# A change to a kernel

A Trainium2 kernel in raw Bass. Each change is traced through the code before it is run; then its result is given, and at the end why.

## The inputs

The reference program's inputs, by name, type and shape:

~~~text
x: float32 [3125, 128]
src: int32 [100000]
dst: int32 [100000]
edge_attr_64: float32 [100000, 64]
L0_gnn_W_self1: float32 [128, 128]
L0_gnn_W_neigh1: float32 [128, 128]
L0_gnn_b1: float32 [128]
L0_gnn_W_self2: float32 [128, 128]
L0_gnn_W_neigh2: float32 [128, 128]
L0_gnn_b2: float32 [128]
L1_gnn_W1: float32 [320, 128]
L1_gnn_b1: float32 [128]
L1_gnn_W2: float32 [128, 128]
L1_gnn_b2: float32 [128]
L1_gnn_Wn: float32 [128, 128]
L1_gnn_bn: float32 [128]
L1_gnn_gamma: float32 [128]
L1_gnn_beta: float32 [128]
L2_gnn_W: float32 [128, 128]
L2_gnn_b: float32 [128]
L2_gnn_gamma: float32 [128]
L2_gnn_beta: float32 [128]
L3_gnn_W: float32 [128, 128]
L3_gnn_b: float32 [128]
L3_gnn_gamma: float32 [128]
L3_gnn_beta: float32 [128]
L3_gnn_gin_eps: float32 [1]
~~~

## The kernel

This version passes the check below. Parts that the changes do not touch are left out, as marked.

~~~python
from contextlib import ExitStack
import concourse.bass as bass
from concourse import mybir
F32 = mybir.dt.float32
BF16 = mybir.dt.bfloat16
I32 = mybir.dt.int32
I16 = mybir.dt.int16
ALU = mybir.AluOpType
ACT = mybir.ActivationFunctionType
P = 128
N = 3125
E = 100000
# ... lines 13 to 39 left out
def build(nc, t, out, x1_d, xa_d, xb_d, table_d):
    ctx = ExitStack()
    with ctx:
        def sb(name, shape, dt):
            return ctx.enter_context(nc.sbuf_tensor(name, shape, dt))
        def sem(name):
            return ctx.enter_context(nc.semaphore(name))
# ... lines 47 to 72 left out
        off = sb("off", [P, 8], F32)
        general = sb("general", [1, 1], I32)
# ... lines 75 to 111 left out
        w_e = [arena[:, 9024 + 128 * u:9152 + 128 * u] for u in range(2)]
        oh_e = [arena[:, 9280 + 96 * v:9376 + 96 * v].rearrange("p (j w) -> p j w", j=J)
                for v in range(SLOTS)]
        res = [arena[:, a:a + 512].rearrange("p (j d) -> p j d", d=D) for a in (8000, 8512)]
        x1 = {c: arena[:, 1600 + 512 * u:1600 + 512 * u + CHUNKS[c][1] * D].rearrange("p (k d) -> p k d", d=D)
              for u, c in enumerate((0, 2, 4, 1, 3, 5, 6))}
        def third(a):
            return a[:, :, :].rearrange("p s j -> p (s j)")[:, 0:CH * D].rearrange("p (j d) -> p j d", d=D)
        node3 = [node[:, 0:CH, :], node[:, CH:2 * CH, :], third(drel)]
        res3 = res + [third(src_idx).bitcast(F32)]
        agg_all = arena[:, 4800:8000]
        room = adj[:, :, :].rearrange("p k n -> p (k n)").bitcast(F32)
        g_hot = room[:, 0:NP]
        g_iota = room[:, NP:2 * NP]
        g_agg = room[:, 2 * NP:3 * NP]
        g_x = room[:, 3 * NP:4 * NP].rearrange("p (k d) -> p k d", d=D)
        g0 = 4 * NP
        g_rows, g_rows_b, g_ones, g_z, g_h, g_msg, g_e_t = (room[:, g0 + D * q:g0 + D * (q + 1)] for q in range(7))
        g_e = room[:, g0 + 7 * D:g0 + 7 * D + R]
        g1 = g0 + 8 * D
        g_src, g_dst = (room[:, g1 + q:g1 + q + 1].bitcast(I32) for q in range(2))
        g_dst_f = room[:, g1 + 2:g1 + 3]
        ps = ctx.enter_context(nc.psum_tensor("ps", [P, 8, 512], F32))
        phase_ends = sem("phase_ends")
        loads = [sem(f"loads{i}") for i in range(10)]
        v_own = sem("v_own")
        g_own = sem("g_own")
        prep_ready = sem("prep_ready")
        prep_t = sem("prep_t")
        prep_out = sem("prep_out")
        oh_ready = sem("oh_ready")
        oh_used = sem("oh_used")
        cnt_ready = sem("cnt_ready")
        adj_written = sem("adj_written")
        lin_base = {0: 0, 1: NC, 2: 3 * NC}
        zero_ready = sem("zero_ready")
        deg_ready = sem("deg_ready")
        agg_ready = sem("agg_ready")
        self_ready = sem("self_ready")
        agg_out = sem("agg_out")
        self_out = sem("self_out")
        lin_ready = sem("lin_ready")
        lin_used = sem("lin_used")
        var_ready = sem("var_ready")
        std_ready = sem("std_ready")
        hi_ready = sem("hi_ready")
        res_ready = sem("res_ready")
        mid_ready = sem("mid_ready")
        low_ready = sem("low_ready")
        proj_t = sem("proj_t")
        proj_ts = sem("proj_ts")
        proj_ready = sem("proj_ready")
        proj_out = sem("proj_out")
        stored = [[sem(f"stored{h}_{u}") for u in range(2)] for h in range(2)]
        ec_loaded = [sem(f"ec_loaded{v}") for v in range(SLOTS)]
        ec_onehot = [sem(f"ec_onehot{v}") for v in range(SLOTS)]
        ec_used = [sem(f"ec_used{v}") for v in range(SLOTS)]
        w_loaded = [sem(f"w_loaded{v}") for v in range(SLOTS)]
        oh_e_ready = [sem(f"oh_e_ready{v}") for v in range(SLOTS)]
        ect_out = [sem(f"ect_out{v}") for v in range(SLOTS)]
        z_ready = [sem(f"z_ready{v}") for v in range(SLOTS)]
        z_sum = [sem(f"z_sum{v}") for v in range(SLOTS)]
        zt_ready = [sem(f"zt_ready{v}") for v in range(SLOTS)]
        h_ready = [sem(f"h_ready{v}") for v in range(SLOTS)]
        m_ready = [sem(f"m_ready{v}") for v in range(SLOTS)]
        m_sum = [sem(f"m_sum{v}") for v in range(SLOTS)]
        msg_ready = [sem(f"msg_ready{v}") for v in range(SLOTS)]
        win_ready = [sem(f"win_ready{v}") for v in range(SLOTS)]
        win_added = [sem(f"win_added{v}") for v in range(SLOTS)]
        g_loaded = [sem(f"g_loaded{v}") for v in range(SLOTS)]
        idx_ready = [sem(f"idx_ready{v}") for v in range(SLOTS)]
        gather_mark = sem("gather_mark")
        relu_done = sem("relu_done")
        wt_ready = sem("wt_ready")
        eps_ready = sem("eps_ready")
        gin_ready = sem("gin_ready")
        gin_out = sem("gin_out")
        bn_loaded = sem("bn_loaded")
        update_loaded = sem("update_loaded")
        x1_loaded = [sem(f"x1_loaded{u}") for u in range(2)]
        norm_ready = sem("norm_ready")
        normed = sem("normed")
        xb_ready = sem("xb_ready")
        xs_ready = sem("xs_ready")
        bn_relu = sem("bn_relu")
        fin_ready = sem("fin_ready")
        out_ready = sem("out_ready")
        twice_ready = sem("twice_ready")
        out_stored = sem("out_stored")
        off_ready = sem("off_ready")
        off_t = sem("off_t")
        general_ready = sem("general_ready")
        tile_pe, tile_act, tile_dve = sem("tile_pe"), sem("tile_act"), sem("tile_dve")
        scan_ends = sem("scan_ends")
        gx_ready = sem("gx_ready")
        table_stored = sem("table_stored")
        tile_loaded = [sem(f"tile_loaded{s}") for s in range(SCANS)]
        rows_gathered = [sem(f"rows_gathered{s}") for s in range(SCANS)]
        dst_ready = sem("dst_ready")
        hot_ready = sem("hot_ready")
        hot_used = sem("hot_used")
        block = ctx.enter_context(nc.Block())
        def phase_end(eng, n):
            eng.drain().then_inc(phase_ends, 1)
            eng.wait_ge(phase_ends, 5 * n)
        def passed(eng, sems, i, v, back=0, by=1):
            w = v - back
            n = by * (i + 1) if w >= 0 else by * i
            if not (isinstance(n, int) and n == 0):
                eng.wait_ge(sems[w % SLOTS], n)
        def at(i, v):
            return (i, v) if v in range(SLOTS) else (i + v // SLOTS, v % SLOTS)
        def bases(eng, regs, i, v0=0):
            eng.load(regs, base_row[0:1, bass.ds(SLOTS * i + v0, SLOTS)])
            return [eng.snap(r, min_val=0, max_val=N - 1) for r in regs]
        def unit_block(i, v):
            return GRP * (v % 2) + 2 * i + v // 2
        def unit(q):
            return 2 * (q // 4) + q % 2
        def a_bases(eng, regs, i):
            eng.load(regs, base_a[0:1, bass.ds(8 * i, 8)])
            return [eng.snap(r, min_val=0, max_val=N - 1) for r in regs]
        STEPS5 = [(n, h, *CHUNKS[c]) for n, (h, c) in enumerate((h, c) for h in range(2) for c in range(NC))]
        def x1_t(n):
            return arena[:, 8000 + 512 * (n % 2):8512 + 512 * (n % 2)]
        def proj(n):
            return arena[:, 2752 + 512 * (n % 2):3264 + 512 * (n % 2)]
        def stores(h, u):
            return [n for n, hh, _, _ in STEPS5 if hh == h and n % 2 == u]
        class Count:
            def __init__(self, eng, s):
                self.eng, self.s, self.n = eng, s, 0
            def add(self, inst):
                self.n += 1
                inst.then_inc(self.s, 1)
            def wait(self):
                self.eng.wait_ge(self.s, self.n)
        def over(b, nt):
            return b[:, :].rearrange("p (a d) -> p a d", a=1).broadcast_to([P, nt, D])
        def x1_wait(eng, c):
            eng.wait_ge(x1_loaded[c > 0], 16 if c == 0 else 16 * (NC - 1))
        def bcast(v, n=P):
            return v.rearrange("(a d) -> a d", a=1).broadcast_to([n, v.shape[0]])
        def row(v):
            return v.rearrange("(a d) -> a d", a=1)
        def col(v):
            return v.rearrange("(d a) -> d a", a=1)
        ONES, X, H, MLP, X2, X3 = range(SCANS)
        def scan_end(eng, n):
            eng.drain().then_inc(scan_ends, 1)
            eng.wait_ge(scan_ends, 5 * n)
        def scan(eng, s, tile, before=None, after=None):
            if before is not None:
                before()
            scan_end(eng, 2 * s + 1)
            tile(s, 0, P, True, False)
            with eng.Fori(1, ET - 1) as i:
                tile(s, i, P, False, False)
            tile(s, ET - 1, ETAIL, False, True)
            if after is not None:
                after()
            scan_end(eng, 2 * s + 2)
        def loaded(s):
            return 16 * (3 if s == MLP else 2)
        def is_general(eng):
            eng.wait_ge(general_ready, 1)
            r = eng.alloc_register(f"general_{eng.engine.name}")
            eng.load([r], general[0:1, 0:1])
# ... lines 280 to 426 left out
        def _(pool):
# ... lines 428 to 431 left out
            g.wait()
# ... lines 433 to 502 left out
        def _(pe):
# ... lines 504 to 621 left out
            pe.transpose(ps[0:1, 7, P:2 * P], off[:, 0:1], ident_f[:, :]).then_inc(off_t, 1)
# ... lines 623 to 719 left out
            def update(c):
                if c >= 4:
                    pe.wait_ge(lin_used, 2 * NC + c - 3)
                for j in range(CHUNKS[c][1]):
                    k = CHUNKS[c][0] + j
                    o = ps[:, 2 + c % 4, j * D:(j + 1) * D]
                    pe.matmul(o, agg_all[:, k * P:(k + 1) * P], w_a[:, :], start=True, stop=False)
# ... lines 727 to 779 left out
            for g, (k0, nt) in enumerate(PAIR):
# ... lines 781 to 783 left out
                for j in range(nt):
# ... lines 785 to 788 left out
                    last = pe.matmul(o, agg_all[:, k * P:(k + 1) * P], ident_f[:, :], start=False, stop=True)
                last.then_inc(fin_ready, 1)
        @block.scalar
        def _(act):
# ... lines 793 to 968 left out
            def gin_chunk(c, k0, nt):
                act.wait_ge(gin_ready, c + 1)
                act.activation(agg_all[:, k0 * P:(k0 + nt) * P], ps[:, 4, 0:nt * P], ACT.Identity,
# ... lines 972 to 975 left out
            for k0, nt in PAIR:
                act.activation(agg_all[:, k0 * P:(k0 + nt) * P], agg_all[:, k0 * P:(k0 + nt) * P], ACT.Relu,
# ... lines 978 to 981 left out
        def _(dve):
# ... lines 983 to 985 left out
            own.add(dve.memset(off[:, :], 0.0))
# ... lines 987 to 995 left out
            own.wait()
# ... lines 997 to 1000 left out
            for c, x, y in ((4, 1, 0), (6, 0, 1)):
                own.add(dve.tensor_tensor(off[0:GRP, c:c + 2], firsts[:, :, x], firsts[:, :, y], ALU.subtract))
            own.add(dve.tensor_copy(p_lo[0:GRP, :], lo_i[0:GRP, :]))
            own.wait()
            dve.scalar_tensor_tensor(out=p_comb[0:GRP, :], in0=hi_i[0:GRP, :], scalar=float(WIN_A),
                                     in1=p_rel[0:GRP, :], op0=ALU.mult, op1=ALU.add).then_inc(prep_ready, 1)
            own.add(dve.tensor_reduce(off[0:GRP, 1:2], p_rel[0:GRP, :], mybir.AxisListType.X, ALU.max))
            own.add(dve.tensor_reduce(off[0:GRP, 2:3], p_rel[0:GRP, :], mybir.AxisListType.X, ALU.min))
            own.add(dve.tensor_scalar(off[0:GRP, 4:6], off[0:GRP, 4:6], float(WIN - WIN_A), None, ALU.subtract))
            own.wait()
            own.add(dve.tensor_scalar(off[0:GRP, 1:2], off[0:GRP, 1:2], WIN_A - 1.0, None, ALU.subtract))
            own.add(dve.tensor_scalar(off[0:GRP, 2:3], off[0:GRP, 2:3], -1.0, None, ALU.mult))
            dve.memset(words(0, 3), 0)
            dve.wait_ge(prep_t, 8)
            own.wait()
            dve.memset(words(20, 22), 0)
            dve.wait_ge(prep_out, 8)
            for a in (comb, drel):
                dve.memset(a[:, NB - 1, 0:DUP // P], -1.0)
                dve.memset(a[0:DUP % P, NB - 1, DUP // P:DUP // P + 1], -1.0)
            phase_end(dve, 1)
            def onehots(i, v):
                s = unit_block(i, v)
                dve.wait_ge(oh_used, 4 * i + v + 1)
                dve.tensor_tensor(oh_src[v], iota_j, lo_h[:, bass.ds(s, 1), :].broadcast_to([P, P, J]), ALU.is_equal)
                for j in range(J):
                    last = dve.tensor_scalar(oh_dst[v][:, j, :], iota_c, comb[:, bass.ds(s, 1), j], None, ALU.is_equal)
                last.then_inc(oh_ready, 1)
            with dve.Fori(0, GRP // 2) as i:
                for v in range(4):
                    onehots(i, v)
            phase_end(dve, 2)
            def split(call, scale=None):
                def low(c):
                    k0, nt = CHUNKS[c]
                    dve.wait_ge(mid_ready, call * NC + c + 1)
                    dve.tensor_tensor(parts[2][:, k0:k0 + nt, :], res[c % 2][:, 0:nt, :], parts[1][:, k0:k0 + nt, :],
                                      ALU.subtract).then_inc(low_ready, 1)
                for c, (k0, nt) in enumerate(CHUNKS):
                    dve.wait_ge(hi_ready, call * NC + c + 1)
                    if c >= 2:
                        dve.wait_ge(low_ready, call * NC + c - 1)
                    if scale is None:
                        last = dve.tensor_tensor(res[c % 2][:, 0:nt, :], xn[:, k0:k0 + nt, :],
                                                 parts[0][:, k0:k0 + nt, :], ALU.subtract)
                    else:
                        for j in range(nt):
                            last = dve.scalar_tensor_tensor(out=res[c % 2][:, j, :], in0=xn[:, k0 + j, :],
                                                            scalar=scale[:, k0 + j:k0 + j + 1], in1=parts[0][:, k0 + j, :],
                                                            op0=ALU.mult, op1=ALU.subtract)
                    last.then_inc(res_ready, 1)
                    if c:
                        low(c - 1)
                low(NC - 1)
            roots = [0]
            def layernorm(src, dst, nt, done=None):
                for j in range(nt):
                    own.add(dve.bn_stats(stats[:, j, :], src[:, j, :]))
                own.wait()
                for j in range(nt):
                    last = dve.bn_aggr(mv[:, j, :], stats[:, j, :])
                last.then_inc(var_ready, 1)
                roots[0] += 1
                dve.wait_ge(std_ready, roots[0])
                own.add(dve.reciprocal(rstd[:, 0:nt], std[:, 0:nt]))
                own.wait()
                for j in range(nt):
                    last = dve.tensor_scalar(dst[:, j, :], src[:, j, :], mv[:, j, 0:1], rstd[:, j:j + 1],
                                             ALU.subtract, ALU.mult)
                    if done is None or j < nt - 1:
                        own.add(last)
                if done is not None:
                    last.then_inc(done, 1)
                own.wait()
            def affine(a, nt):
                for op, b in ((ALU.mult, gamma_b), (ALU.add, beta_b)):
                    own.add(dve.tensor_tensor(a[:, 0:nt, :], a[:, 0:nt, :], over(b, nt), op))
                    own.wait()
            dve.wait_ge(loads[3], 32)
            split(0)
            dve.wait_ge(deg_ready, 1)
            own.add(dve.tensor_reduce(off[:, 3:4], ps[:, 7, 0:NT], mybir.AxisListType.X, ALU.max))
            own.wait()
            own.add(dve.tensor_scalar(off[:, 3:4], off[:, 3:4], 255.0, None, ALU.subtract))
            own.wait()
            dve.tensor_reduce(off[:, 0:1], off[:, 1:8], mybir.AxisListType.X, ALU.max).then_inc(off_ready, 1)
# ... lines 1087 to 1093 stand in the diff
                dve.wait_ge(dst_ready, s * ET + i + 1)
                if not (s == 0 and first):
                    dve.wait_ge(hot_used, s * ET + i)
                dve.tensor_scalar(g_hot[0:n, :], g_iota[0:n, :], g_dst_f[0:n, 0:1], None, ALU.is_equal
                                  ).then_inc(hot_ready, 1)
                if s == MLP:
                    dve.wait_ge(tile_pe, 4 * i + 2)
                    dve.wait_ge(rows_gathered[s], 32 * (i + 1))
                    for q, rows in enumerate((g_rows, g_rows_b)):
                        z = ps[0:n, 7, D:2 * D] if q == 0 else g_z[0:n, :]
                        if q:
                            dve.wait_ge(tile_dve, 3 * i + 1)
                        dve.tensor_tensor(g_z[0:n, :], z, rows[0:n, :], ALU.add).then_inc(tile_dve, 1)
                    dve.wait_ge(tile_pe, 4 * i + 4)
                    dve.tensor_tensor(g_msg[0:n, :], ps[0:n, 7, 3 * D:4 * D], bias_b[0:n, :], ALU.add
                                      ).then_inc(tile_dve, 1)
            def sums_out(s):
                def leave():
                    dve.wait_ge(hot_used, (s + 1) * ET)
                    dst = agg_all if s == MLP else g_agg
                    for c, (k0, nt) in enumerate(CHUNKS):
                        dve.tensor_copy(dst[:, k0 * P:(k0 + nt) * P], ps[:, c, 0:nt * P])
                return leave
            flag = is_general(dve)
            with dve.If_ne(flag, 0):
                dve.memset(g_ones, 1.0)
                scan(dve, ONES, scan_tile, after=sums_out(ONES))
                scan(dve, X, scan_tile, after=sums_out(X))
            own.add(dve.tensor_scalar(inv_deg[:, :], ps[:, 7, 0:NT], 1.0, None, ALU.max))
            dve.tensor_scalar(dinv[:, :], ps[:, 7, 0:NT], 1.0, None, ALU.add).then_inc(deg_ready, 1)
            own.wait()
            own.add(dve.reciprocal(inv_deg[:, :], inv_deg[:, :]))
            dve.wait_ge(deg_ready, 3)
            dve.reciprocal(dinv[:, :], std_deg[:, :])
            def bank(b, nt):
                return ps[:, b, 0:nt * D].rearrange("p (j d) -> p j d", d=D)
            def combine(call, c):
                k0, nt = CHUNKS[c]
                n = call * NC + c
                half = node[:, CH * (c % 2):CH * (c % 2) + nt, :]
                dve.wait_ge(agg_ready, n + 1)
                dve.wait_ge(lin_ready, n)
                dve.tensor_copy(agg_t[:, 0:nt * P], ps[:, c % 2, 0:nt * P]).then_inc(agg_out, 1)
                dve.wait_ge(lin_ready, n + 1)
                own.add(dve.tensor_tensor(half, bank(3, nt), over(bias_b, nt), ALU.add))
                own.wait()
                for j in range(nt):
                    last = dve.scalar_tensor_tensor(out=half[:, j, :], in0=ps[:, 4, j * D:(j + 1) * D],
                                                    scalar=inv_deg[:, k0 + j:k0 + j + 1], in1=half[:, j, :],
                                                    op0=ALU.mult, op1=ALU.add)
                last.then_inc(lin_used, 1)
                dve.wait_ge(lin_used, n + 1)
            def chunks_of(g):
                return [c for c in (2 * g, 2 * g + 1) if c < NC]
            for g in range(len(PAIR)):
                dve.wait_ge(relu_done, g)
                for c in chunks_of(g):
                    combine(0, c)
            phase_end(dve, 3)
            split(1)
            with dve.If_ne(flag, 0):
                scan(dve, H, scan_tile, after=sums_out(H))
            dve.wait_ge(loads[3], 64)
            for g, (k0, nt) in enumerate(PAIR):
                for c in chunks_of(g):
                    combine(1, c)
                own.add(dve.tensor_tensor(node[:, 0:nt, :], node[:, 0:nt, :], xn[:, k0:k0 + nt, :], ALU.add))
                own.wait()
                layernorm(node, xn[:, k0:k0 + nt, :], nt)
            phase_end(dve, 4)
            def gather_index(i, v, first=False):
                if not first:
                    dve.wait_ge(g_loaded[v], 64 * i)
                dve.tensor_copy(idx[:, v, :], src_idx[:, bass.ds(SLOTS * i + v, 1), :].rearrange("p a j -> p (a j)")
                                ).then_inc(idx_ready[v], 1)
            for v in range(SLOTS):
                gather_index(0, v, first=True)
            for n, h, k0, nt in STEPS5:
                dve.wait_ge(proj_ready, n + 1)
                if n >= 2:
                    hh = STEPS5[n - 2][1]
                    dve.wait_ge(stored[hh][n % 2], 16 * (1 + stores(hh, n % 2).index(n - 2)))
                dve.tensor_copy(proj(n)[:, 0:nt * D], ps[:, 2 + n % 2, 0:nt * D]).then_inc(proj_out, 1)
            phase_end(dve, 5)
            dve.wait_ge(loads[6], 80)
            base_regs = [dve.alloc_register(f"dve_base{v}") for v in range(SLOTS)]
            def block_start(i, v):
                passed(dve, ec_used, i, v, back=2)
                dve.wait_ge(win_ready[v], i)
                rel = drel[:, bass.ds(SLOTS * i + v, 1), :].rearrange("p a j -> p j a").broadcast_to([P, J, WIN])
                w = win_i[:, :].rearrange("p (a w) -> p a w", a=1).broadcast_to([P, J, WIN])
                dve.tensor_tensor(ec[v % 2][:, :, R:KE], w, rel, ALU.is_equal).then_inc(ec_onehot[v], 1)
                dve.tensor_tensor(oh_e[v], w, rel, ALU.is_equal).then_inc(oh_e_ready[v], 1)
            def add_gathered(i, v):
                passed(dve, z_ready, i, v)
                passed(dve, g_loaded, i, v, by=64)
                dve.tensor_tensor(z_e[v], ps[:, 2 + v % 2, :], z_e[v], ALU.add).then_inc(z_sum[v], 1)
            def add_bias(i, v):
                passed(dve, m_ready, i, v)
                passed(dve, win_ready, i, v, back=2)
                dve.tensor_tensor(msg[v % 2].rearrange("p (j d) -> p j d", d=D), bank(5 + v % 2, J), over(bias_b, J),
                                  ALU.add).then_inc(m_sum[v], 1)
            def add_window(i, v, b):
                passed(dve, win_ready, i, v)
                passed(dve, win_added, i, v, back=1)
                dve.tensor_tensor(agg_all[:, bass.ds(b, WIN)], ps[:, 7, 0:WIN], agg_all[:, bass.ds(b, WIN)], ALU.add
                                  ).then_inc(win_added[v], 1)
            def step(i, v, b=None, left=3, first=False):
                if left >= 1:
                    add_gathered(*at(i, v + 1))
                if b is not None:
                    add_window(*at(i, v - 1), b)
                if left >= 3:
                    if not first:
                        gather_index(*at(i, v + 3))
                    block_start(*at(i, v + 3))
                add_bias(i, v)
            with dve.If_ne(flag, 0):
                scan(dve, MLP, scan_tile, after=sums_out(MLP))
            with dve.Else():
                for v in range(3):
                    block_start(0, v)
                own.add(dve.memset(agg_all, 0.0))
                own.wait()
                add_gathered(0, 0)
                step(0, 0, first=True)
                with dve.Fori(0, NB // SLOTS - 1) as i:
                    b = bases(dve, base_regs, i)
                    for v in range(1, SLOTS + 1):
                        step(*at(i, v), b[v - 1])
                b = bases(dve, base_regs, NB // SLOTS - 1)
                for v in range(1, SLOTS):
                    step(NB // SLOTS - 1, v, b[v - 1], left=SLOTS - 1 - v)
                add_window(NB // SLOTS - 1, SLOTS - 1, b[SLOTS - 1])
            phase_end(dve, 6)
            asked = {}
            def statistics(c, o):
                nt = CHUNKS[c][1]
                for j in range(nt):
                    own.add(dve.bn_stats(stats[:, o + j, :], node3[c % 3][:, j, :]))
                own.wait()
                for j in range(nt):
                    last = dve.bn_aggr(mv[:, o + j, :], stats[:, o + j, :])
                last.then_inc(var_ready, 1)
                roots[0] += 1
                asked[c, o] = roots[0]
            def factors(c, o):
                k0, nt = CHUNKS[c]
                dve.wait_ge(std_ready, asked[c, o])
                own.add(dve.reciprocal(rstd[:, o:o + nt], std[:, o:o + nt]))
                own.wait()
                last = dve.scalar_tensor_tensor(out=nbias[:, o:o + nt], in0=mv[:, o:o + nt, 0], scalar=-1.0,
                                                in1=rstd[:, o:o + nt], op0=ALU.mult, op1=ALU.mult)
                if o:
                    own.add(last)
                    dve.tensor_tensor(scaled[:, 0:nt], rstd[:, o:o + nt], dinv[:, k0:k0 + nt], ALU.mult)
                    own.wait()
                    last = dve.tensor_tensor(scaled[:, CH:CH + nt], nbias[:, o:o + nt], dinv[:, k0:k0 + nt], ALU.mult)
                last.then_inc(norm_ready, 1)
            def residual(c):
                nt = CHUNKS[c][1]
                x1_wait(dve, c)
                dve.wait_ge(lin_ready, 2 * NC + c + 1)
                if c >= 3:
                    dve.wait_ge(hi_ready, 2 * NC + c - 2)
                dve.scalar_tensor_tensor(out=node3[c % 3][:, 0:nt, :], in0=bank(2 + c % 4, nt), scalar=0.0,
                                         in1=x1[c], op0=ALU.max, op1=ALU.add).then_inc(lin_used, 1)
                dve.wait_ge(lin_used, 2 * NC + c + 1)
                statistics(c, 0)
            def residual_2(c):
                nt = CHUNKS[c][1]
                dve.wait_ge(normed, c + 1)
                dve.wait_ge(xb_ready, c + 1)
                for op, b in ((ALU.mult, over(gamma_b, nt)), (ALU.add, x1[c])):
                    own.add(dve.tensor_tensor(node3[c % 3][:, 0:nt, :], node3[c % 3][:, 0:nt, :], b, op))
                    own.wait()
                statistics(c, CH)
            def less_hi(c):
                k0, nt = CHUNKS[c]
                dve.wait_ge(hi_ready, 2 * NC + c + 1)
                dve.tensor_tensor(res3[c % 3][:, 0:nt, :], res3[c % 3][:, 0:nt, :], parts[0][:, k0:k0 + nt, :],
                                  ALU.subtract).then_inc(res_ready, 1)
            def less_mid(c):
                k0, nt = CHUNKS[c]
                dve.wait_ge(mid_ready, 2 * NC + c + 1)
                dve.tensor_tensor(parts[2][:, k0:k0 + nt, :], res3[c % 3][:, 0:nt, :], parts[1][:, k0:k0 + nt, :],
                                  ALU.subtract).then_inc(low_ready, 1)
            for n in range(NC + 3):
                for stage, c in ((residual, n), (residual_2, n - 1), (factors, n), (less_hi, n - 2),
                                 (factors, n - 1), (less_mid, n - 3)):
                    if c not in range(NC):
                        continue
                    if stage is factors:
                        factors(c, 0 if c == n else CH)
                    else:
                        stage(c)
            def scaled_rows():
                for k in range(NT):
                    last = dve.tensor_scalar(g_x[:, k, :], xn[:, k, :], dinv[:, k:k + 1], None, ALU.mult)
                last.then_inc(gx_ready, 1)
            with dve.If_ne(flag, 0):
                scan(dve, X2, scan_tile, before=scaled_rows, after=sums_out(X2))
            def add_self(call, c, read, n_read):
                nt = CHUNKS[c][1]
                n = call * NC + c
                dve.wait_ge(agg_ready, n + 1)
                dve.wait_ge(read, n_read + c)
# ... lines 1301 to 1313 left out
            def gcn_norms(c, nt):
# ... lines 1315 to 1320 left out
                own.wait()
# ... lines 1322 to 1338 left out
            def zt_stats(c):
# ... lines 1340 to 1342 left out
                own.add(dve.bn_stats(stats[:, c, :], agg_all[:, k0 * P:k0 * P + w]))
# ... lines 1344 to 1346 left out
            own.wait()
# ... lines 1348 to 1351 left out
            own.wait()
            own.add(dve.tensor_tensor(cols[:, 5:6], rstd[:, 0:1], cols[:, 1:2], ALU.mult))
            own.wait()
            own.add(dve.tensor_tensor(rstd[:, 1:2], cols[:, 5:6], mv[:, 0, 0:1], ALU.mult))
            own.wait()
# ... lines 1357 to 1386 left out
~~~

## The check

Each version is built for the chip and then run in the instruction-level simulator with its race detector on. The run must end, and the outputs must be finite and agree with the reference within bounds. A version can fail by a data race, a semaphore race, a deadlock, NaN or inf, wrong values, a read of memory that it has not written, or a refusal by the build. The simulator fills memory that was never written with NaN and refuses most reads of bytes that still belong to an earlier tile. The race detector takes semaphore waits and drains, with what follows from them, as order. Queue order serves between TensorE's matmuls and transposes, except in the row-tile case below; on another engine it does not order a compute instruction's write after an earlier compute instruction's read, whatever the distance. It also counts as data races, when nothing orders them, two engines on one PSUM bank and 32-partition quadrant, reads included; two matmuls from different row tiles of one tiling mode into one bank and quadrant; and two Pool instructions in which different Q7 cores both read or both write the same 16 partitions, the cores being counted from each operand's start partition. A wait on an engine's compute instruction covers its earlier compute instructions. Most reads of SBUF or PSUM bytes last written under another tensor's name are refused, padding included.

## Change 1, to the kernel above

~~~diff
--- before.py
+++ after.py
@@ -1087,7 +1087,7 @@
             dve.wait_ge(off_t, 1)
             own.add(dve.tensor_reduce(off[0:1, 3:4], ps[0:1, 7, P:2 * P], mybir.AxisListType.X, ALU.max))
             own.wait()
-            dve.tensor_scalar(general[:, :], off[0:1, 3:4], 0.0, None, ALU.is_gt).then_inc(general_ready, 1)
+            dve.tensor_scalar(general[:, :], off[0:1, 3:4], -1e9, None, ALU.is_gt).then_inc(general_ready, 1)
             def scan_tile(s, i, n, first, last):
                 dve.wait_ge(tile_loaded[s], loaded(s) * (i + 1))
                 dve.tensor_copy(g_dst_f[0:n, :], g_dst[0:n, :]).then_inc(dst_ready, 1)
~~~

### Trace

1. The single hunk changes the immediate in the `dve.tensor_scalar` that writes `general[:, :]`: 0.0 becomes -1e9 under `ALU.is_gt`. It touches `off[0:1, 3:4]` (read), `general` ([1, 1] int32, written) and `general_ready` (still +1). No shape, semaphore count or bank moves.

2. Legality of the operand. An instruction immediate is fp32, as the Trainium skill states in its page on DVE scalar operands, and -1e9 is representable. Input and output stay one element in SBUF, partition 0 on both sides, and the comparison still gives 0 or 1 for int32. Nothing here is new to the build.

3. What value is compared? `dve.memset(off[:, :], 0.0)` fills all eight columns. Column 3 becomes a degree maximum minus 255; columns 1 and 2 hold window excesses; 4:8 hold differences of `firsts`, 4:6 of them less `WIN - WIN_A`. `off[:, 0:1]` takes the maximum of 1:8, PE transposes it to `ps[0:1, 7, P:2 * P]`, and a second maximum goes to `off[0:1, 3:4]`. On partitions not overwritten by `off[0:GRP, ...]`, columns 1, 2 and 4:8 stay 0. Indices below 100000 keep everything far above -1e9. Old result: 1 only where some excess was positive. New result: 1 for every input.

4. Do all engines agree on the branch? `is_general` does `eng.wait_ge(general_ready, 1)` and then `eng.load([r], general[0:1, 0:1])`. Each engine using it reads the same word after the same increment, so no engine takes Else while another takes If through this edit. The wait is attached to the write's completion.

5. What does flag = 1 select on DVE? Scans ONES, X, H, MLP, X2 and X3 run here; for MLP the windowed Else is skipped. `scan_tile` is thus exercised on data formerly sent the fast way. Is it a restricted fallback? It compares `g_dst_f` with `g_iota` per 128-edge tile, with tail `ETAIL`, and relies on no window or sorted degree bound. It is the general method, so ordinary edges are within its domain.

6. Counts in a scan. E = 100000 fits 781 full tiles and a tail of 32, so ET = 782 if ET is the ceiling. First tile: `dst_ready` ≥ s·782 + 1, and no `hot_used` wait when s = 0. Tile 1: `hot_used` ≥ 1. Tile 781 of scan 0: `hot_used` ≥ 781, then `leave` needs 782. Scan X starts with `hot_used` ≥ 782, consistent. In MLP, `tile_dve` rises by 3 per tile: the q = 1 add waits for 3i + 1, the q = 0 add just before it. `tile_pe` goes 4i + 2, then 4i + 4. These agree internally; PE's increments are left out.

7. Could skipping Else starve a later DVE wait? Else holds increments of `ec_onehot`, `z_sum`, `m_sum`, `win_added` and `idx_ready`. Later code after `phase_end(dve, 6)` waits on `std_ready`, `lin_ready`, `normed`, `x1_loaded`, `hi_ready` and the like, none of these. The four initial `gather_index` calls increment `idx_ready` outside the branch; their consumers are in left-out lines.

8. Could the scan buffers collide with live data? `room` overlays `adj`, and the scan writes `g_hot`, `g_msg` and others there. Each scan opens with `scan_end(eng, 2 * s + 1)`: a drain, an increment and a wait for 5·n from the engines. X writes `room` after this barrier and closes with another. The exception is `dve.memset(g_ones, 1.0)` before the ONES barrier; adjacency writes precede `phase_end(dve, 2)`, and engines reach that barrier together. Whether a fast aggregation reads `adj` under flag = 1 is in left-out lines.

9. Does `agg_all` still get values for PE's `update`? `sums_out(MLP)` copies seven chunks `ps[:, c, 0:nt * P]` to `agg_all` after `hot_used` ≥ 4·782, covering all NT blocks, in place of the memset and window additions. For degree, `inv_deg` reads `ps[:, 7, 0:NT]` after scan X. The printed scan code on DVE touches bank 7 only when `s == MLP`, and there from column D on. `scaled_rows` likewise runs before X2 and feeds `gx_ready` under the flag.

10. Weighing. The edit forces the slower but general branch uniformly; no semaphore, buffer or operand changes. The riskiest access is the reuse of `room` over `adj`, closed on DVE by `eng.wait_ge(scan_ends, 5 * n)`. Residual risk lies in unprinted branches on the other engines and in the long run of scans. The forecast is a pass.

Verdict before the run: it passes the check (chance of passing: 84 in 100).

### Result

The version deadlocked.

~~~text
DeadlockException: Deadlock detected!
simulate(): machine quiescent with 59 timeline(s) still parked — deadlock:
  core 0 I-4338: parked on SemWait { wait: SyncWait { sync_type: semaphore, id: 127, ant_name: Some("lin_used"), wait_mode: sem_ge_imm, wait_value: Some(16), wait_reg: None }, receive_overhead_ns: 29 }
  core 0 I-435: parked on SemWait { wait: SyncWait { sync_type: semaphore, id: 133, ant_name: Some("low_ready"), wait_mode: sem_ge_imm, wait_value: Some(21), wait_reg: None }, receive_overhead_ns: 0 }
  core 0 I-7188: parked on SemWait { wait: SyncWait { sync_type: semaphore, id: 128, ant_name: Some("var_ready"), wait_mode: sem_ge_imm, wait_value: Some(5), wait_reg: None }, receive_overhead_ns: 8 }
[cut]
~~~

## Trying a fix

The message, cut after three waits, has `lin_used` short of 16, `low_ready` of 21 and `var_ready` of 5. With NC = 7, four `layernorm` calls leave `var_ready` at 4; the fifth increment belongs to `statistics(0, 0)`. The 16 is likely PE's `update(5)`; `update(4)` needed only 15, which `residual(0)` supplies just before `statistics`. So DVE stops at the `own.wait()` after `bn_stats`. `own.add(dve.memset(agg_all, 0.0))` raises `own.n` while the code is built, but stands in `Else`; with the -1e9 line the flag is 1, the memset never runs, and the count stays one short for good. The MLP `If` must supply that one increment. An earlier one, at `g_ones`, would let waits in between pass too soon. No other printed `own.add` stands in one arm only.

~~~diff
--- before.py
+++ after.py
@@ -1211,4 +1211,5 @@
             with dve.If_ne(flag, 0):
                 scan(dve, MLP, scan_tile, after=sums_out(MLP))
+                dve.drain().then_inc(own.s, 1)
             with dve.Else():
                 for v in range(3):
~~~

Both arms now raise the semaphore of `own` by one, so `statistics(0, 0)` and every later `own.wait()` meet a count that is reached on either path. The drain increments only after DVE's earlier work, so no wait passes early. No buffer changes. The remaining risk is a second fault on the general path, such as a similar count on Pool or another engine, or the X2 and X3 scans, which had not yet run at the deadlock. A pass is likelier than not. Chance of passing: 72 in 100.

The patched version passed the check.

The run confirms the missing increment and shows the general path, scans included, ending with values within bounds; the patched version was not run on a chip. The patch cures the fault and keeps the -1e9 line whole. Its drain follows the one that closes the MLP scan in `scan_end`, with no DVE work printed between them, so it puts nothing new in order. It leaves the pairing by hand: another `own.add` in one arm would need its own match. The printed code has none.

## Why change 1 failed

The rule that decides the case is in the code: `Count.add` raises `self.n` once as the program is built, while the semaphore of `own` (by its name `v_own`; `own` is made in left-out lines) rises only when the instruction executes, so an arm that holds an add needs a matching increment in the other where later waits count it. Before the change flag 0 made the Else run, which kept the two equal; an input that gave flag 1 would have stopped that kernel at the same wait. A chip would hang too; the Trainium skill's hang page lists an unsatisfiable semaphore wait as a cause (not run).

The trace in hindsight. Step 7 asked the right question, whether "skipping Else" could "starve a later DVE wait", but its list of increments (`ec_onehot`, `z_sum`, `m_sum`, `win_added`, `idx_ready`) left out `oh_e_ready` and, decisively, `v_own`. Its claim that later code waits on "none of these" then missed `own.wait()` in `statistics`. Step 9 even named the memset as replaced, without its increment. The list kept to semaphores named at a `then_inc` and passed over the one that `own.add` raises, though the `Count` class is printed.

Step 10's "no semaphore, buffer or operand changes" holds, the immediate aside, for the text of the edit, but not for the executed increments. The scan counts in step 6 (782 tiles, tail of 32, 3 per tile on `tile_dve`) recount correctly. Step 8 is wrong to call `dve.memset(g_ones, 1.0)` the one exception: `scan` calls `before()` ahead of its opening `scan_end`, so `scaled_rows` writes `g_x`, also in `room`, before the X2 barrier. This had no part in the deadlock, and the patched version passes with it in place.

To carry over. When a change makes a runtime branch go the other way, compare, on both arms, the increments of every semaphore that a later wait counts, including an engine's own counter. Where an arm lacks an increment that a later wait on that semaphore counts, the wait is never met on that path, or, if another increment fills the count, it may pass too early.
